# A change to a kernel

A Trainium2 kernel in Tile. Each change is traced through the code before it is run; then its result is given, and at the end why.

## The inputs

The reference program's inputs, by name, type and shape:

~~~text
x: float32 [16, 128, 256]
ctx_512: float32 [16, 128, 128]
itok_BxS2xS_0_7: int32 [16, 128, 128]
L0_attn_W_Q: float32 [16, 256, 64]
L0_attn_b_Q: float32 [16, 64]
L0_attn_W_K: float32 [16, 256, 64]
L0_attn_b_K: float32 [16, 64]
L0_attn_W_V: float32 [16, 256, 64]
L0_attn_b_V: float32 [16, 64]
L0_attn_W_O: float32 [16, 64, 256]
L0_attn_b_O: float32 [256]
L0_xattn_proj_in: float32 [8, 512, 256]
L0_xattn_proj_out: float32 [8, 256, 512]
L0_ffn_router_w: float32 [256, 16]
L0_ffn_wg_r: float32 [16, 256, 64]
L0_ffn_wu_r: float32 [16, 256, 64]
L0_ffn_wd_r: float32 [16, 64, 256]
L0_ffn_wg_s: float32 [2, 256, 128]
L0_ffn_wu_s: float32 [2, 256, 128]
L0_ffn_wd_s: float32 [2, 128, 256]
L1_attn_Wqkv: float32 [256, 768]
L1_attn_Wproj: float32 [256, 256]
L1_attn_bproj: float32 [256]
L1_xattn_Wq: float32 [256, 256]
L1_xattn_bq: float32 [256]
L1_xattn_Wk: float32 [128, 256]
L1_xattn_bk: float32 [256]
L1_xattn_Wv: float32 [128, 256]
L1_xattn_bv: float32 [256]
L1_xattn_Wo: float32 [256, 256]
L1_xattn_bo: float32 [256]
L1_ffn_gate_w: float32 [8, 256]
L1_ffn_gate_b: float32 [8]
L1_ffn_rms_w: float32 [8]
L1_ffn_w1: float32 [8, 256, 512]
L1_ffn_b1: float32 [8, 512]
L1_ffn_w2: float32 [8, 512, 256]
L1_ffn_b2: float32 [8, 256]
~~~

## The kernel

This version passes the check below.

~~~python
from contextlib import ExitStack
import concourse.bass as bass
import concourse.tile as tile
from concourse import mybir
from concourse.masks import make_identity
from concourse._compat import with_exitstack
F32 = mybir.dt.float32
I32 = mybir.dt.int32
AF = mybir.ActivationFunctionType
ALU = mybir.AluOpType
AX = mybir.AxisListType
P = 128
D = 256
KC = D // P
NB = 16
GB = 4
NG = NB // GB
T = GB * P
NH = 16
LAG = 2
EPS = 1e-5
EPS_RMS = 2.0 ** -23
@with_exitstack
def kernel_body(ctx: ExitStack, tc: tile.TileContext, a: dict, out: bass.AP):
    nc = tc.nc
    cp = ctx.enter_context(tc.tile_pool(name="const", bufs=1))
    wp = ctx.enter_context(tc.tile_pool(name="weights", bufs=9))
    xp = ctx.enter_context(tc.tile_pool(name="acts", bufs=5))
    p2 = ctx.enter_context(tc.tile_pool(name="p2", bufs=2))
    p3 = ctx.enter_context(tc.tile_pool(name="p3", bufs=3))
    p4 = ctx.enter_context(tc.tile_pool(name="p4", bufs=4))
    sp = ctx.enter_context(tc.tile_pool(name="small", bufs=4))
    ps = ctx.enter_context(tc.tile_pool(name="psum", bufs=2, space=bass.MemoryType.PSUM))
    def bank(tag):
        return ps.tile([P, T], F32, tag=tag, name=f"ps{tag}")
    def weight(name):
        return wp.tile([P, 2048], F32, tag="w8", name=name)
    def load_x(g):
        x = xp.tile([P, GB, D], F32, tag="x", name="x")
        nc.sync.dma_start(
            out=x, in_=a["x"][g * GB:(g + 1) * GB].rearrange("b p d -> p b d")
        )
        return x
    def load_w(name, *parts):
        w = weight(name)
        views, at = [], 0
        for part in parts:
            p_, r, c = part.shape
            v = w[:, at:at + r * c].rearrange("p (r c) -> p r c", r=r)
            nc.sync.dma_start(out=v, in_=part)
            views.append(v)
            at += r * c
        return views if len(views) > 1 else views[0]
    xs = [load_x(0)]
    wq0 = load_w("wq0", a["L0_attn_W_Q"])
    wk0 = load_w("wk0", a["L0_attn_W_K"])
    wv0 = load_w("wv0", a["L0_attn_W_V"])
    xs += [load_x(g) for g in range(1, NG)]
    wo0 = load_w("wo0", a["L0_attn_W_O"])
    def load_expert0(e):
        return load_w(f"we0_{e}", a["L0_xattn_proj_in"][e], a["L0_xattn_proj_out"][e])
    def load_expert1(e):
        return load_w(f"we1_{e}", a["L1_ffn_w1"][e], a["L1_ffn_w2"][e])
    ident = cp.tile([P, P], F32, tag="ident", name="ident")
    make_identity(nc, ident)
    ones = cp.tile([P, P], F32, tag="ones", name="ones")
    nc.gpsimd.memset(ones, 1.0)
    mhalf = cp.tile([P, GB], F32, tag="mhalf", name="mhalf")
    nc.gpsimd.memset(mhalf, -0.5)
    def keep_where(t, pattern, base, mult, fill):
        nc.gpsimd.affine_select(
            out=t, in_=t, pattern=pattern, compare_op=ALU.is_ge,
            fill=fill, base=base, channel_multiplier=mult,
        )
    def masks(name, fill, width):
        got = []
        for kind, kept, other in (("m", 1.0, 0.0), ("a", 0.0, fill)):
            t = cp.tile([P, P], F32, tag=name + kind, name=name + kind)
            nc.gpsimd.memset(t, kept)
            if width is None:
                keep_where(t, [[-1, P]], 0, 1, other)
            else:
                keep_where(t, [[-1, P]], width, 1, other)
                keep_where(t, [[1, P]], width, -1, other)
            got.append(t)
        return got
    causal = masks("causal", -100000.0, None)
    band = masks("band", -1000000000.0, 8)
    half = cp.tile([P, 2], F32, tag="half", name="half")
    nc.gpsimd.memset(half, 1.0)
    keep_where(half, [[-64, 2]], 0, 1, 0.0)
    keep_where(half, [[64, 2]], 63, -1, 0.0)
    hm = cp.tile([P, 8], F32, tag="hm", name="hm")
    nc.gpsimd.memset(hm, 1.0)
    keep_where(hm, [[-16, 8]], 0, 1, 0.0)
    keep_where(hm, [[16, 8]], 15, -1, 0.0)
    order = cp.tile([P, GB, 16], F32, tag="order", name="order")
    nc.gpsimd.iota(
        order, pattern=[[0, GB], [1, 16]], base=-16, channel_multiplier=0,
        allow_small_or_imprecise_dtypes=True,
    )
    def const(name, shape, src):
        t = cp.tile(shape, F32, tag=name, name=name)
        nc.gpsimd.dma_start(out=t, in_=src)
        return t
    def row(name):
        n = a[name].shape[1]
        return const("r_" + name, [1, n], a[name])
    def spread(name):
        n = a[name].shape[1]
        return const("b_" + name, [P, n], a[name].to_broadcast([P, n]))
    bq0 = const("bq0", [P, 8], a["L0_attn_b_Q"])
    bk0 = const("bk0", [P, 8], a["L0_attn_b_K"])
    bk0h = cp.tile([P, 2, 8], F32, tag="bk0h", name="bk0h")
    for h in range(2):
        nc.vector.tensor_scalar(bk0h[:, h, :], bk0, half[:, h:h + 1], None, ALU.mult)
    bv0 = spread("L0_attn_b_V")
    bo0 = row("L0_attn_b_O")
    ctxs = cp.tile([P, NB, P], F32, tag="ctx", name="ctx")
    nc.gpsimd.dma_start(out=ctxs, in_=a["ctx_512"].rearrange("b k s -> k b s"))
    rw = const("rw", [P, KC, 16], a["L0_ffn_router_w"])
    bp1 = row("L1_attn_bproj")
    bq1 = const("bq1", [P, KC], a["L1_xattn_bq"])
    bk1 = const("bk1", [P, KC], a["L1_xattn_bk"])
    bv1 = spread("L1_xattn_bv")
    bo1 = row("L1_xattn_bo")
    gw = const("gw", [P, KC, 8], a["L1_ffn_gate_w"])
    gb = row("L1_ffn_gate_b")
    rms = spread("L1_ffn_rms_w")
    b1 = const("b1", [P, 32], a["L1_ffn_b1"])
    b2 = const("b2", [8, D], a["L1_ffn_b2"])
    def transposed(x):
        xT = xp.tile([P, KC, T], F32, tag="xT", name="xT")
        for c in range(KC):
            pt = bank("D")
            for b in range(GB):
                nc.tensor.transpose(
                    pt[:, b * P:(b + 1) * P], x[:, b, c * P:(c + 1) * P], ident
                )
            if c == 0:
                nc.vector.tensor_copy(xT[:, c, :], pt)
            else:
                nc.scalar.copy(xT[:, c, :], pt)
        return xT
    class Norm:
        def __init__(self):
            self.r = xp.tile([P, GB, D], F32, tag="x", name="xn")
            self.mv = sp.tile([P, GB, 2], F32, tag="mv", name="mv")
        def add(self, b, x, y, scale=None):
            r = self.r[:, b, :]
            if scale is None:
                nc.vector.tensor_tensor(r, y, x[:, b, :], ALU.add)
            else:
                nc.vector.scalar_tensor_tensor(
                    out=r, in0=y, scalar=scale, in1=x[:, b, :],
                    op0=ALU.mult, op1=ALU.add,
                )
            st = sp.tile([P, 6], F32, tag="st", name="st")
            nc.vector.bn_stats(st, r)
            nc.vector.bn_aggr(self.mv[:, b, :], st)
        def done(self):
            ve = sp.tile([P, GB], F32, tag="ve", name="ve")
            nc.vector.tensor_scalar(ve, self.mv[:, :, 1], EPS, None, ALU.add)
            rstd = sp.tile([P, GB], F32, tag="rstd", name="rstd")
            nc.gpsimd.tensor_tensor(rstd, ve, mhalf, ALU.pow)
            for b in range(GB):
                nc.vector.tensor_scalar(
                    self.r[:, b, :], self.r[:, b, :],
                    self.mv[:, b, 0:1], rstd[:, b:b + 1], ALU.subtract, ALU.mult,
                )
            return self.r
    def project(pt, w, cols, xT):
        for c in range(KC):
            nc.tensor.matmul(
                pt, lhsT=w[:, c, cols], rhs=xT[:, c, :], start=c == 0, stop=c == KC - 1
            )
    def softmax(s, mask):
        if mask is not None:
            sm = p3.tile([P, 4, P], F32, tag="s", name="sm")
            wide = [m.unsqueeze(1).to_broadcast([P, 4, P]) for m in mask]
            nc.vector.tensor_tensor(sm, s, wide[0], ALU.mult)
            nc.gpsimd.tensor_tensor(sm, sm, wide[1], ALU.add)
            s = sm
        nmax = sp.tile([P, 4], F32, tag="nmax", name="nmax")
        nc.vector.tensor_reduce(nmax, s, AX.X, ALU.max, negate=True)
        e = p3.tile([P, 4, P], F32, tag="p", name="e")
        total = sp.tile([P, 4], F32, tag="total", name="total")
        for h in range(4):
            nc.scalar.activation(
                e[:, h, :], s[:, h, :], AF.Exp, bias=nmax[:, h:h + 1],
                accum_out=total[:, h:h + 1],
            )
        inv = sp.tile([P, 4], F32, tag="inv", name="inv")
        nc.vector.reciprocal(inv, total)
        return e, inv
    def attend(z, e, inv, v):
        width = z.shape[2]
        pt = bank("B").rearrange("p (h q) -> p h q", h=4)
        for h in range(4):
            nc.tensor.transpose(pt[:, h, :], e[:, h, :], ident)
        eT = p3.tile([P, 4, P], F32, tag="pt", name="eT")
        nc.scalar.copy(eT, pt)
        n = 4 * width
        pz = bank("D")[:, :n]
        for h in range(4):
            cols = slice(h * width, (h + 1) * width)
            nc.tensor.matmul(pz[:, cols], lhsT=eT[:, h, :], rhs=v[:, cols], start=True, stop=True)
        nc.vector.tensor_tensor(
            z, pz.rearrange("p (h e) -> p h e", h=4),
            inv.unsqueeze(2).to_broadcast([P, 4, width]), ALU.mult,
        )
    def turned(zT, z):
        pt = bank("D")[:, :D].rearrange("p (c q) -> p c q", c=2)
        for c in range(2):
            nc.tensor.transpose(pt[:, c, :], z[:, c * P:(c + 1) * P], ident)
        nc.scalar.copy(zT, pt)
    def pipelined(first, second, units):
        ahead = []
        for u in units:
            ahead.append((u, first(u)))
            if len(ahead) > LAG:
                u0, got = ahead.pop(0)
                second(u0, got)
        for u0, got in ahead:
            second(u0, got)
    def attention0(x, xT):
        norm = Norm()
        qkv = {}
        zT = [None] * 4
        def project_quad(j):
            qT = p2.tile([P, 2, T], F32, tag="qT", name="qT")
            kT = p2.tile([P, 2, 2, T], F32, tag="kT", name="kT")
            v = p2.tile([P, GB, D], F32, tag="v", name="v")
            for i in range(2):
                c = 2 * j + i
                cols = slice(c * P, (c + 1) * P)
                pq = bank("C")
                project(pq, wq0, cols, xT)
                nc.vector.tensor_scalar(
                    qT[:, i, :], pq, bq0[:, c:c + 1], 0.125, ALU.add, ALU.mult
                )
                pk = bank("C")
                project(pk, wk0, cols, xT)
                for h in range(2):
                    nc.scalar.activation(
                        kT[:, i, h, :], pk, AF.Identity,
                        bias=bk0h[:, h, c:c + 1], scale=half[:, h:h + 1],
                    )
            cols = slice(j * D, (j + 1) * D)
            for b in range(0, GB, 2):
                pv = bank("C").rearrange("p (b f) -> p b f", b=2)
                for i in range(2):
                    for c in range(KC):
                        nc.tensor.matmul(
                            pv[:, i, :], lhsT=xT[:, c, (b + i) * P:(b + i + 1) * P],
                            rhs=wv0[:, c, cols], start=c == 0, stop=c == KC - 1,
                        )
                nc.vector.tensor_tensor(
                    v[:, b:b + 2, :], pv,
                    bv0[:, cols].unsqueeze(1).to_broadcast([P, 2, D]), ALU.add,
                )
            qkv[j] = qT, kT, v
        def scores(u):
            j, b = u
            if b == 0:
                project_quad(j)
            qT, kT, _ = qkv[j]
            s = bank("A").rearrange("p (h k) -> p h k", h=4)
            at = slice(b * P, (b + 1) * P)
            for i in range(2):
                nc.tensor.matmul(
                    s[:, 2 * i:2 * i + 2, :], lhsT=qT[:, i, at], rhs=kT[:, i, :, at],
                    start=True, stop=True,
                )
            return softmax(s, causal)
        def values(u, got):
            j, b = u
            z = p2.tile([P, D], F32, tag="z", name="z")
            attend(z.rearrange("p (h e) -> p h e", h=4), *got, qkv[j][2][:, b, :])
            if b == 0:
                zT[j] = p4.tile([P, 2, T], F32, tag="big", name="zT")
            turned(zT[j][:, :, b * P:(b + 1) * P], z)
            if j == 3:
                po = bank("C")[:, :D]
                nc.tensor.matmul(po, lhsT=ones[0:1, :], rhs=bo0, start=True, stop=False)
                for c in range(8):
                    nc.tensor.matmul(
                        po, lhsT=zT[c // 2][:, c % 2, b * P:(b + 1) * P], rhs=wo0[:, c, :],
                        start=False, stop=c == 7,
                    )
                norm.add(b, x, po)
        pipelined(scores, values, [(j, b) for j in range(4) for b in range(GB)])
        return norm.done()
    def attention16(x, qT, kT, v, wo, bo, mask):
        norm = Norm()
        zs = {}
        blocks = {}
        def scores(u):
            b, j = u
            at = slice(b * P, (b + 1) * P)
            if j % 2 == 0:
                kb = p4.tile([P, 8, P], F32, tag="big", name="kb")
                nc.gpsimd.tensor_tensor(
                    kb, kT[:, j // 2, at].unsqueeze(1).to_broadcast([P, 8, P]),
                    hm.unsqueeze(2).to_broadcast([P, 8, P]), ALU.mult,
                )
                blocks[b, j // 2] = kb
            kb = blocks[b, j // 2]
            s = bank("A")
            nc.tensor.matmul(
                s, lhsT=qT[:, j // 2, at],
                rhs=kb[:, (j % 2) * 4:(j % 2) * 4 + 4, :].rearrange("p h k -> p (h k)"),
                start=True, stop=True,
            )
            return softmax(s.rearrange("p (h k) -> p h k", h=4), mask)
        def values(u, got):
            b, j = u
            if j == 0:
                zs[b] = p2.tile([P, D], F32, tag="z", name="z")
            cols = slice(j * 64, (j + 1) * 64)
            attend(zs[b][:, cols].rearrange("p (h e) -> p h e", h=4), *got, v[:, b, cols])
            if j == 3:
                zT = p3.tile([P, 2, P], F32, tag="pt", name="zT16")
                turned(zT, zs[b])
                po = bank("C")[:, :D]
                nc.tensor.matmul(po, lhsT=ones[0:1, :], rhs=bo, start=True, stop=False)
                for c in range(KC):
                    nc.tensor.matmul(
                        po, lhsT=zT[:, c, :], rhs=wo[:, c, :], start=False, stop=c == KC - 1
                    )
                norm.add(b, x, po)
        pipelined(scores, values, [(b, j) for b in range(GB) for j in range(4)])
        return norm.done()
    def queries16(xT, w, bias):
        qT = p2.tile([P, KC, T], F32, tag="qT", name="qT")
        for c in range(KC):
            pq = bank("C")
            project(pq, w, slice(c * P, (c + 1) * P), xT)
            if bias is None:
                nc.vector.tensor_scalar(qT[:, c, :], pq, 0.25, None, ALU.mult)
            else:
                nc.vector.tensor_scalar(
                    qT[:, c, :], pq, bias[:, c:c + 1], 0.25, ALU.add, ALU.mult
                )
        return qT
    def attention1(x, xT):
        wqkv, wo = w_attn1
        qT = queries16(xT, wqkv, None)
        kT = p2.tile([P, KC, T], F32, tag="kT", name="kT")
        for c in range(KC):
            pk = bank("C")
            project(pk, wqkv, slice(D + c * P, D + (c + 1) * P), xT)
            nc.scalar.copy(kT[:, c, :], pk)
        v = p2.tile([P, GB, D], F32, tag="v", name="v")
        for b in range(0, GB, 2):
            pv = bank("C").rearrange("p (b f) -> p b f", b=2)
            for i in range(2):
                for c in range(KC):
                    nc.tensor.matmul(
                        pv[:, i, :], lhsT=xT[:, c, (b + i) * P:(b + i + 1) * P],
                        rhs=wqkv[:, c, 2 * D:3 * D], start=c == 0, stop=c == KC - 1,
                    )
            nc.scalar.copy(v[:, b:b + 2, :], pv)
        return attention16(x, qT, kT, v, wo, bp1, band)
    def cross1(x, xT, g):
        wq, wk, wv, wo = w_cross1
        qT = queries16(xT, wq, bq1)
        pc = bank("D")
        for b in range(GB):
            nc.tensor.transpose(pc[:, b * P:(b + 1) * P], ctxs[:, g * GB + b, :], ident)
        cT = p3.tile([P, T], F32, tag="s", name="cT")
        nc.vector.tensor_copy(cT, pc)
        kT = p2.tile([P, KC, T], F32, tag="kT", name="kT")
        for c in range(KC):
            pk = bank("C")
            nc.tensor.matmul(
                pk, lhsT=wk[:, 0, c * P:(c + 1) * P], rhs=cT, start=True, stop=True
            )
            nc.scalar.activation(kT[:, c, :], pk, AF.Identity, bias=bk1[:, c:c + 1])
        v = p2.tile([P, GB, D], F32, tag="v", name="v")
        for b in range(0, GB, 2):
            pv = bank("C").rearrange("p (b f) -> p b f", b=2)
            for i in range(2):
                nc.tensor.matmul(
                    pv[:, i, :], lhsT=cT[:, (b + i) * P:(b + i + 1) * P], rhs=wv[:, 0, :],
                    start=True, stop=True,
                )
            nc.vector.tensor_tensor(
                v[:, b:b + 2, :], pv, bv1.unsqueeze(1).to_broadcast([P, 2, D]), ALU.add
            )
        return attention16(x, qT, kT, v, wo, bo1, None)
    def accumulate(hidden, down, n, start=None):
        acc = [bank(t)[:, :D] for t in "AABB"]
        if start is not None:
            for b in range(GB):
                start(acc[b])
        held = hidden(0)
        for i in range(n):
            ahead = hidden(i + 1) if i + 1 < n else None
            for b in range(GB):
                nc.tensor.matmul(
                    acc[b], lhsT=held[:, b * P:(b + 1) * P], rhs=down(i),
                    start=i == 0 and start is None, stop=i == n - 1,
                )
            held = ahead
        return acc
    def ensemble0(x, xT, g):
        it = p2.tile([P, GB, P], I32, tag="v", name="it")
        nc.sync.dma_start(
            out=it, in_=a["itok_BxS2xS_0_7"][g * GB:(g + 1) * GB].rearrange("b k s -> k b s")
        )
        cx = ctxs[:, g * GB:(g + 1) * GB, :].rearrange("p b s -> p (b s)")
        gates = {}
        def gate(e):
            chose = p3.tile([P, T], F32, tag="s", name="chose")
            nc.vector.scalar_tensor_tensor(
                out=chose, in0=it.rearrange("p b s -> p (b s)"), scalar=float(e), in1=cx,
                op0=ALU.is_equal, op1=ALU.mult,
            )
            pg = bank("D")
            nc.tensor.matmul(pg, lhsT=ones, rhs=chose, start=True, stop=True)
            gt = p3.tile([P, T], F32, tag="p", name="gt")
            nc.scalar.copy(gt, pg)
            return gt
        def hidden(i):
            e, c = divmod(i, 4)
            if i == 0:
                gates[0] = gate(0)
            if c == 1 and e < 7:
                gates[e + 1] = gate(e + 1)
            ph = bank("C")
            project(ph, w_exp0[e][0], slice(c * P, (c + 1) * P), xT)
            hT = p3.tile([P, T], F32, tag="pt", name="hT")
            nc.vector.scalar_tensor_tensor(
                out=hT, in0=ph, scalar=0.0, in1=gates[e], op0=ALU.max, op1=ALU.mult
            )
            return hT
        acc = accumulate(hidden, lambda i: w_exp0[i // 4][1][:, i % 4, :], 32)
        norm = Norm()
        for b in range(GB):
            norm.add(b, x, acc[b])
        return norm.done()
    def small(tag, n=16):
        return p2.tile([P, GB, n], F32, tag=tag, name=tag)
    def narrow(tag):
        return p2.tile([P, GB], F32, tag=tag, name=tag)
    def wide(t, n):
        return t.unsqueeze(2).to_broadcast([P, GB, n])
    def spreader():
        sel = p4.tile([16, 1024], F32, tag="big", name="sel")
        nc.gpsimd.memset(sel, 1.0)
        keep_where(sel, [[1, 1024]], 0, -64, 0.0)
        keep_where(sel, [[-1, 1024]], 63, 64, 0.0)
        return sel
    def route(xT):
        pl = bank("D")[:, :GB * 16].rearrange("p (b e) -> p b e", b=GB)
        for b in range(GB):
            for c in range(KC):
                nc.tensor.matmul(
                    pl[:, b, :], lhsT=xT[:, c, b * P:(b + 1) * P], rhs=rw[:, c, :],
                    start=c == 0, stop=c == KC - 1,
                )
        nm = narrow("r_nm")
        nc.vector.tensor_reduce(nm, pl, AX.X, ALU.max, negate=True)
        pr = small("r_p")
        nc.vector.tensor_tensor(pr, pl, wide(nm, 16), ALU.add)
        nc.scalar.activation(pr, pr, AF.Exp)
        tot = narrow("r_t")
        nc.vector.tensor_reduce(tot, pr, AX.X, ALU.add)
        nc.vector.reciprocal(tot, tot)
        nc.vector.tensor_tensor(pr, pr, wide(tot, 16), ALU.mult)
        def best(p, k):
            m = narrow(f"r_m{k}")
            nc.vector.tensor_reduce(m, p, AX.X, ALU.max)
            at = small(f"r_at{k}")
            nc.vector.tensor_tensor(at, p, wide(m, 16), ALU.is_equal)
            nc.vector.tensor_tensor(at, at, order, ALU.mult)
            first = narrow(f"r_f{k}")
            nc.vector.tensor_reduce(first, at, AX.X, ALU.min)
            one = small(f"r_o{k}")
            nc.vector.tensor_tensor(one, at, wide(first, 16), ALU.is_equal)
            return m, one
        m1, o1 = best(pr, 1)
        rest = small("r_rest")
        nc.vector.scalar_tensor_tensor(
            out=rest, in0=o1, scalar=-2.0, in1=pr, op0=ALU.mult, op1=ALU.add
        )
        m2, o2 = best(rest, 2)
        den = narrow("r_den")
        nc.vector.tensor_tensor(den, m1, m2, ALU.add)
        nc.vector.tensor_scalar(den, den, 1e-9, None, ALU.add)
        nc.vector.reciprocal(den, den)
        for m, o in ((m1, o1), (m2, o2)):
            nc.vector.tensor_tensor(m, m, den, ALU.mult)
            nc.vector.tensor_tensor(o, o, wide(m, 16), ALU.mult)
        nc.vector.tensor_tensor(o1, o1, o2, ALU.add)
        pt = bank("D")[0:16, :]
        for b in range(GB):
            nc.tensor.transpose(pt[:, b * P:(b + 1) * P], o1[:, b, :], ident)
        comb = p2.tile([16, T], F32, tag="qT", name="comb")
        nc.vector.tensor_copy(comb, pt)
        return comb
    def experts0(x, xT):
        wgr, wur, wdr = w_ffn0
        wgs, wus, wds = w_shared0
        comb = route(xT)
        def hidden(i):
            shared = i < 2
            j = i if shared else i - 2
            cols = slice(j * P, (j + 1) * P)
            pg = bank("C")
            project(pg, wgs if shared else wgr, cols, xT)
            pu = bank("D")
            project(pu, wus if shared else wur, cols, xT)
            sg = p3.tile([P, T], F32, tag="s", name="sg")
            nc.scalar.activation(sg, pg, AF.Silu)
            hT = p3.tile([P, T], F32, tag="pt", name="hT")
            if shared:
                nc.vector.tensor_tensor(hT, sg, pu, ALU.mult)
            else:
                pc = bank("C")
                nc.tensor.matmul(pc, lhsT=sel[:, cols], rhs=comb, start=True, stop=True)
                gu = p3.tile([P, T], F32, tag="p", name="gu")
                nc.vector.tensor_tensor(gu, sg, pu, ALU.mult)
                nc.vector.tensor_tensor(hT, gu, pc, ALU.mult)
            return hT
        acc = accumulate(hidden, lambda i: wds[:, i, :] if i < 2 else wdr[:, i - 2, :], 10)
        norm = Norm()
        for b in range(GB):
            norm.add(b, x, acc[b])
        return norm.done()
    def gate1(xT):
        pl = bank("D")[:, :GB * 8].rearrange("p (b e) -> p b e", b=GB)
        for b in range(GB):
            nc.tensor.matmul(pl[:, b, :], lhsT=ones[0:1, :], rhs=gb, start=True, stop=False)
            for c in range(KC):
                nc.tensor.matmul(
                    pl[:, b, :], lhsT=xT[:, c, b * P:(b + 1) * P], rhs=gw[:, c, :],
                    start=False, stop=c == KC - 1,
                )
        lo = small("g_l", 8)
        nc.vector.tensor_copy(lo, pl)
        sq = small("g_s", 8)
        nc.vector.tensor_tensor(sq, lo, lo, ALU.mult)
        ms = narrow("g_ms")
        nc.vector.tensor_reduce(ms, sq, AX.X, ALU.add)
        nc.vector.tensor_scalar(ms, ms, 0.125, EPS_RMS, ALU.mult, ALU.add)
        rs = narrow("g_rs")
        nc.gpsimd.tensor_tensor(rs, ms, mhalf, ALU.pow)
        nc.vector.tensor_tensor(lo, lo, wide(rs, 8), ALU.mult)
        nc.vector.tensor_tensor(
            lo, lo, rms.unsqueeze(1).to_broadcast([P, GB, 8]), ALU.mult
        )
        nm = narrow("g_nm")
        nc.vector.tensor_reduce(nm, lo, AX.X, ALU.max, negate=True)
        nc.vector.tensor_tensor(lo, lo, wide(nm, 8), ALU.add)
        nc.scalar.activation(lo, lo, AF.Exp, scale=2.0)
        g = narrow("g_g")
        nc.vector.tensor_reduce(g, lo, AX.X, ALU.add)
        nc.vector.reciprocal(g, g)
        den = narrow("g_d")
        nc.vector.tensor_scalar(den, g, 1e-6, None, ALU.add)
        nc.vector.reciprocal(den, den)
        nc.vector.tensor_tensor(g, g, den, ALU.mult)
        return g
    def experts1(x, xT):
        ng = gate1(xT)
        def hidden(i):
            e, c = divmod(i, 4)
            ph = bank("C")
            project(ph, w_exp1[e][0], slice(c * P, (c + 1) * P), xT)
            hT = p3.tile([P, T], F32, tag="pt", name="hT")
            nc.scalar.activation(hT, ph, AF.Gelu, bias=b1[:, i:i + 1])
            return hT
        def biases(acc):
            nc.tensor.matmul(acc, lhsT=ones[0:8, :], rhs=b2, start=True, stop=False)
        acc = accumulate(hidden, lambda i: w_exp1[i // 4][1][:, i % 4, :], 32, biases)
        norm = Norm()
        for b in range(GB):
            norm.add(b, x, acc[b], ng[:, b:b + 1])
        return norm.done()
    def layer(f, xs, xTs, last=False):
        ys, yTs = [], []
        for g in range(NG):
            y = f(xs[g], xTs[g], g)
            ys.append(y)
            if last:
                nc.sync.dma_start(
                    out=out[g * GB:(g + 1) * GB].rearrange("b p d -> p b d"), in_=y
                )
            else:
                yTs.append(transposed(y))
        return ys, yTs
    w_exp0 = [load_expert0(e) for e in range(5)]
    xTs = [transposed(x) for x in xs]
    xs, xTs = layer(lambda x, xT, g: attention0(x, xT), xs, xTs)
    w_exp0 += [load_expert0(e) for e in range(5, 8)]
    w_ffn0 = [load_w("wgr", a["L0_ffn_wg_r"])]
    xs, xTs = layer(ensemble0, xs, xTs)
    w_ffn0 += [load_w("wur", a["L0_ffn_wu_r"]), load_w("wdr", a["L0_ffn_wd_r"])]
    w_shared0 = load_w("ws", a["L0_ffn_wg_s"], a["L0_ffn_wu_s"], a["L0_ffn_wd_s"])
    w_attn1 = load_w("wa1", a["L1_attn_Wqkv"], a["L1_attn_Wproj"])
    w_cross1 = load_w(
        "wx1", a["L1_xattn_Wq"], a["L1_xattn_Wk"], a["L1_xattn_Wv"], a["L1_xattn_Wo"]
    )
    w_exp1 = [load_expert1(e) for e in range(3)]
    sel = spreader()
    xs, xTs = layer(lambda x, xT, g: experts0(x, xT), xs, xTs)
    w_exp1 += [load_expert1(e) for e in range(3, 7)]
    xs, xTs = layer(lambda x, xT, g: attention1(x, xT), xs, xTs)
    w_exp1.append(load_expert1(7))
    xs, xTs = layer(cross1, xs, xTs)
    layer(lambda x, xT, g: experts1(x, xT), xs, xTs, last=True)
def _layouts(inputs):
    import numpy as np
    v = {k: np.asarray(t) for k, t in inputs.items()}
    def chunks(w):
        *lead, k, n = w.shape
        w = w.reshape(*lead, k // P, P, n)
        return np.swapaxes(w, -3, -2)
    def heads(w):
        return np.transpose(w, (1, 0, 2)).reshape(w.shape[1], -1)
    o = {k: v[k] for k in ("x", "ctx_512", "itok_BxS2xS_0_7")}
    for k in ("W_Q", "W_K", "W_V"):
        o[f"L0_attn_{k}"] = chunks(heads(v[f"L0_attn_{k}"]))
    o["L0_attn_W_O"] = chunks(v["L0_attn_W_O"].reshape(-1, D))
    for k in ("b_Q", "b_K"):
        o[f"L0_attn_{k}"] = v[f"L0_attn_{k}"].reshape(8, P).T
    o["L0_attn_b_V"] = v["L0_attn_b_V"].reshape(1, -1)
    o["L0_attn_b_O"] = v["L0_attn_b_O"].reshape(1, -1)
    for k in ("proj_in", "proj_out"):
        o[f"L0_xattn_{k}"] = chunks(np.swapaxes(v[f"L0_xattn_{k}"], 1, 2))
    o["L0_ffn_router_w"] = chunks(v["L0_ffn_router_w"])
    for k in ("wg_r", "wu_r", "wg_s", "wu_s"):
        o[f"L0_ffn_{k}"] = chunks(heads(v[f"L0_ffn_{k}"]))
    for k in ("wd_r", "wd_s"):
        o[f"L0_ffn_{k}"] = chunks(v[f"L0_ffn_{k}"].reshape(-1, D))
    o["L1_attn_Wqkv"] = chunks(v["L1_attn_Wqkv"])
    o["L1_attn_Wproj"] = chunks(v["L1_attn_Wproj"])
    o["L1_attn_bproj"] = v["L1_attn_bproj"].reshape(1, -1)
    for k in ("Wq", "Wk", "Wv"):
        o[f"L1_xattn_{k}"] = chunks(v[f"L1_xattn_{k}"])
    o["L1_xattn_Wo"] = chunks(v["L1_xattn_Wo"])
    for k in ("bq", "bk"):
        o[f"L1_xattn_{k}"] = v[f"L1_xattn_{k}"].reshape(KC, P).T
    for k in ("bv", "bo"):
        o[f"L1_xattn_{k}"] = v[f"L1_xattn_{k}"].reshape(1, -1)
    o["L1_ffn_gate_w"] = chunks(v["L1_ffn_gate_w"].T)
    for k in ("gate_b", "rms_w"):
        o[f"L1_ffn_{k}"] = v[f"L1_ffn_{k}"].reshape(1, -1)
    for k in ("w1", "w2"):
        o[f"L1_ffn_{k}"] = chunks(v[f"L1_ffn_{k}"])
    o["L1_ffn_b1"] = v["L1_ffn_b1"].reshape(32, P).T
    o["L1_ffn_b2"] = v["L1_ffn_b2"]
    return {k: np.ascontiguousarray(t) for k, t in o.items()}
def kernel(**inputs):
    import concourse.bacc as _bacc
    from concourse.bass_utils import run_bass_kernel_spmd as _run
    nc = _bacc.Bacc("TRN2", target_bir_lowering=False, num_devices=1)
    arrays, args = {}, {}
    for name, t in _layouts(inputs).items():
        arrays[f"in_{name}"] = t
        args[name] = nc.dram_tensor(
            f"in_{name}", t.shape, mybir.dt.from_np(t.dtype), kind="ExternalInput"
        ).ap()
    out = nc.dram_tensor("out_0", (NB, P, D), F32, kind="ExternalOutput").ap()
    with tile.TileContext(nc) as tc:
        kernel_body(tc, args, out)
    r = _run(nc, [arrays], core_ids=[0])
    return r.results[0]["out_0"]
~~~

## The check

Each version is built for the chip and then run in the instruction-level simulator with its race detector on. The run must end, and the outputs must be finite and agree with the reference within bounds. A version can fail by a data race, a semaphore race, a deadlock, NaN or inf, wrong values, a read of memory that it has not written, or a refusal by the build. The simulator fills memory that was never written with NaN and refuses most reads of bytes that still belong to an earlier tile. Tile gives a tile its slot at its first write; tiles of one tag take their slots in the order in which the code first writes them, while other ready work may be reordered; a deadlock over slots is found when the kernel is built. The race detector takes semaphore waits and drains, with what follows from them, as order. Queue order serves between TensorE's matmuls and transposes, except in the row-tile case below; on another engine it does not order a compute instruction's write after an earlier compute instruction's read, whatever the distance. It also counts as data races, when nothing orders them, two engines on one PSUM bank and 32-partition quadrant, reads included; two matmuls from different row tiles of one tiling mode into one bank and quadrant; and two Pool instructions in which different Q7 cores both read or both write the same 16 partitions, the cores being counted from each operand's start partition. A wait on an engine's compute instruction covers its earlier compute instructions. Most reads of SBUF or PSUM bytes last written under another tensor's name are refused, padding included.

## Change 1, to the kernel above

~~~diff
--- before.py
+++ after.py
@@ -24,25 +24,22 @@
 def kernel_body(ctx: ExitStack, tc: tile.TileContext, a: dict, out: bass.AP):
     nc = tc.nc
     cp = ctx.enter_context(tc.tile_pool(name="const", bufs=1))
-    wp = ctx.enter_context(tc.tile_pool(name="weights", bufs=9))
+    wp = ctx.enter_context(tc.tile_pool(name="weights", bufs=3))
     xp = ctx.enter_context(tc.tile_pool(name="acts", bufs=5))
     p2 = ctx.enter_context(tc.tile_pool(name="p2", bufs=2))
     p3 = ctx.enter_context(tc.tile_pool(name="p3", bufs=3))
-    p4 = ctx.enter_context(tc.tile_pool(name="p4", bufs=4))
     sp = ctx.enter_context(tc.tile_pool(name="small", bufs=4))
     ps = ctx.enter_context(tc.tile_pool(name="psum", bufs=2, space=bass.MemoryType.PSUM))
     def bank(tag):
         return ps.tile([P, T], F32, tag=tag, name=f"ps{tag}")
-    def weight(name):
-        return wp.tile([P, 2048], F32, tag="w8", name=name)
     def load_x(g):
         x = xp.tile([P, GB, D], F32, tag="x", name="x")
         nc.sync.dma_start(
             out=x, in_=a["x"][g * GB:(g + 1) * GB].rearrange("b p d -> p b d")
         )
         return x
-    def load_w(name, *parts):
-        w = weight(name)
+    def load_w(pool, name, *parts):
+        w = pool.tile([P, 2048], F32, tag=pool.name, name=name)
         views, at = [], 0
         for part in parts:
             p_, r, c = part.shape
@@ -51,16 +48,21 @@
             views.append(v)
             at += r * c
         return views if len(views) > 1 else views[0]
+    first = ExitStack()
+    f1 = first.enter_context(tc.tile_pool(name="first1", bufs=4))
+    f3 = first.enter_context(tc.tile_pool(name="first3", bufs=1))
+    fz = first.enter_context(tc.tile_pool(name="firstz", bufs=4))
+    f2 = first.enter_context(tc.tile_pool(name="first2", bufs=2))
     xs = [load_x(0)]
-    wq0 = load_w("wq0", a["L0_attn_W_Q"])
-    wk0 = load_w("wk0", a["L0_attn_W_K"])
-    wv0 = load_w("wv0", a["L0_attn_W_V"])
+    wq0 = load_w(f1, "wq0", a["L0_attn_W_Q"])
+    wk0 = load_w(f1, "wk0", a["L0_attn_W_K"])
+    wv0 = load_w(f1, "wv0", a["L0_attn_W_V"])
     xs += [load_x(g) for g in range(1, NG)]
-    wo0 = load_w("wo0", a["L0_attn_W_O"])
+    wo0 = load_w(f1, "wo0", a["L0_attn_W_O"])
     def load_expert0(e):
-        return load_w(f"we0_{e}", a["L0_xattn_proj_in"][e], a["L0_xattn_proj_out"][e])
+        return load_w(wp, f"we0_{e}", a["L0_xattn_proj_in"][e], a["L0_xattn_proj_out"][e])
     def load_expert1(e):
-        return load_w(f"we1_{e}", a["L1_ffn_w1"][e], a["L1_ffn_w2"][e])
+        return load_w(wp, f"we1_{e}", a["L1_ffn_w1"][e], a["L1_ffn_w2"][e])
     ident = cp.tile([P, P], F32, tag="ident", name="ident")
     make_identity(nc, ident)
     ones = cp.tile([P, P], F32, tag="ones", name="ones")
@@ -99,23 +101,23 @@
         order, pattern=[[0, GB], [1, 16]], base=-16, channel_multiplier=0,
         allow_small_or_imprecise_dtypes=True,
     )
-    def const(name, shape, src):
-        t = cp.tile(shape, F32, tag=name, name=name)
+    def const(name, shape, src, pool=None):
+        t = (pool or cp).tile(shape, F32, tag=name, name=name)
         nc.gpsimd.dma_start(out=t, in_=src)
         return t
-    def row(name):
+    def row(name, pool=None):
         n = a[name].shape[1]
-        return const("r_" + name, [1, n], a[name])
-    def spread(name):
+        return const("r_" + name, [1, n], a[name], pool)
+    def spread(name, pool=None):
         n = a[name].shape[1]
-        return const("b_" + name, [P, n], a[name].to_broadcast([P, n]))
+        return const("b_" + name, [P, n], a[name].to_broadcast([P, n]), pool)
     bq0 = const("bq0", [P, 8], a["L0_attn_b_Q"])
     bk0 = const("bk0", [P, 8], a["L0_attn_b_K"])
     bk0h = cp.tile([P, 2, 8], F32, tag="bk0h", name="bk0h")
     for h in range(2):
         nc.vector.tensor_scalar(bk0h[:, h, :], bk0, half[:, h:h + 1], None, ALU.mult)
-    bv0 = spread("L0_attn_b_V")
-    bo0 = row("L0_attn_b_O")
+    bv0 = spread("L0_attn_b_V", f3)
+    bo0 = row("L0_attn_b_O", f3)
     ctxs = cp.tile([P, NB, P], F32, tag="ctx", name="ctx")
     nc.gpsimd.dma_start(out=ctxs, in_=a["ctx_512"].rearrange("b k s -> k b s"))
     rw = const("rw", [P, KC, 16], a["L0_ffn_router_w"])
@@ -132,7 +134,7 @@
     def transposed(x):
         xT = xp.tile([P, KC, T], F32, tag="xT", name="xT")
         for c in range(KC):
-            pt = bank("D")
+            pt = bank("O")
             for b in range(GB):
                 nc.tensor.transpose(
                     pt[:, b * P:(b + 1) * P], x[:, b, c * P:(c + 1) * P], ident
@@ -195,13 +197,13 @@
         return e, inv
     def attend(z, e, inv, v):
         width = z.shape[2]
-        pt = bank("B").rearrange("p (h q) -> p h q", h=4)
+        pt = bank("O").rearrange("p (h q) -> p h q", h=4)
         for h in range(4):
             nc.tensor.transpose(pt[:, h, :], e[:, h, :], ident)
         eT = p3.tile([P, 4, P], F32, tag="pt", name="eT")
         nc.scalar.copy(eT, pt)
         n = 4 * width
-        pz = bank("D")[:, :n]
+        pz = bank("O")[:, :n]
         for h in range(4):
             cols = slice(h * width, (h + 1) * width)
             nc.tensor.matmul(pz[:, cols], lhsT=eT[:, h, :], rhs=v[:, cols], start=True, stop=True)
@@ -210,7 +212,7 @@
             inv.unsqueeze(2).to_broadcast([P, 4, width]), ALU.mult,
         )
     def turned(zT, z):
-        pt = bank("D")[:, :D].rearrange("p (c q) -> p c q", c=2)
+        pt = bank("O")[:, :D].rearrange("p (c q) -> p c q", c=2)
         for c in range(2):
             nc.tensor.transpose(pt[:, c, :], z[:, c * P:(c + 1) * P], ident)
         nc.scalar.copy(zT, pt)
@@ -229,17 +231,17 @@
         zT = [None] * 4
         def project_quad(j):
             qT = p2.tile([P, 2, T], F32, tag="qT", name="qT")
-            kT = p2.tile([P, 2, 2, T], F32, tag="kT", name="kT")
+            kT = f2.tile([P, 2, 2, T], F32, tag="kT", name="kT")
             v = p2.tile([P, GB, D], F32, tag="v", name="v")
             for i in range(2):
                 c = 2 * j + i
                 cols = slice(c * P, (c + 1) * P)
-                pq = bank("C")
+                pq = bank("O")
                 project(pq, wq0, cols, xT)
                 nc.vector.tensor_scalar(
                     qT[:, i, :], pq, bq0[:, c:c + 1], 0.125, ALU.add, ALU.mult
                 )
-                pk = bank("C")
+                pk = bank("O")
                 project(pk, wk0, cols, xT)
                 for h in range(2):
                     nc.scalar.activation(
@@ -248,7 +250,7 @@
                     )
             cols = slice(j * D, (j + 1) * D)
             for b in range(0, GB, 2):
-                pv = bank("C").rearrange("p (b f) -> p b f", b=2)
+                pv = bank("O").rearrange("p (b f) -> p b f", b=2)
                 for i in range(2):
                     for c in range(KC):
                         nc.tensor.matmul(
@@ -265,7 +267,7 @@
             if b == 0:
                 project_quad(j)
             qT, kT, _ = qkv[j]
-            s = bank("A").rearrange("p (h k) -> p h k", h=4)
+            s = bank("S").rearrange("p (h k) -> p h k", h=4)
             at = slice(b * P, (b + 1) * P)
             for i in range(2):
                 nc.tensor.matmul(
@@ -278,10 +280,10 @@
             z = p2.tile([P, D], F32, tag="z", name="z")
             attend(z.rearrange("p (h e) -> p h e", h=4), *got, qkv[j][2][:, b, :])
             if b == 0:
-                zT[j] = p4.tile([P, 2, T], F32, tag="big", name="zT")
+                zT[j] = fz.tile([P, 2, T], F32, tag="zT", name="zT")
             turned(zT[j][:, :, b * P:(b + 1) * P], z)
             if j == 3:
-                po = bank("C")[:, :D]
+                po = bank("O")[:, :D]
                 nc.tensor.matmul(po, lhsT=ones[0:1, :], rhs=bo0, start=True, stop=False)
                 for c in range(8):
                     nc.tensor.matmul(
@@ -299,14 +301,14 @@
             b, j = u
             at = slice(b * P, (b + 1) * P)
             if j % 2 == 0:
-                kb = p4.tile([P, 8, P], F32, tag="big", name="kb")
+                kb = later["p3"].tile([P, 8, P], F32, tag="kb", name="kb")
                 nc.gpsimd.tensor_tensor(
                     kb, kT[:, j // 2, at].unsqueeze(1).to_broadcast([P, 8, P]),
                     hm.unsqueeze(2).to_broadcast([P, 8, P]), ALU.mult,
                 )
                 blocks[b, j // 2] = kb
             kb = blocks[b, j // 2]
-            s = bank("A")
+            s = bank("S")
             nc.tensor.matmul(
                 s, lhsT=qT[:, j // 2, at],
                 rhs=kb[:, (j % 2) * 4:(j % 2) * 4 + 4, :].rearrange("p h k -> p (h k)"),
@@ -322,7 +324,7 @@
             if j == 3:
                 zT = p3.tile([P, 2, P], F32, tag="pt", name="zT16")
                 turned(zT, zs[b])
-                po = bank("C")[:, :D]
+                po = bank("O")[:, :D]
                 nc.tensor.matmul(po, lhsT=ones[0:1, :], rhs=bo, start=True, stop=False)
                 for c in range(KC):
                     nc.tensor.matmul(
@@ -334,7 +336,7 @@
     def queries16(xT, w, bias):
         qT = p2.tile([P, KC, T], F32, tag="qT", name="qT")
         for c in range(KC):
-            pq = bank("C")
+            pq = bank("O")
             project(pq, w, slice(c * P, (c + 1) * P), xT)
             if bias is None:
                 nc.vector.tensor_scalar(qT[:, c, :], pq, 0.25, None, ALU.mult)
@@ -346,14 +348,14 @@
     def attention1(x, xT):
         wqkv, wo = w_attn1
         qT = queries16(xT, wqkv, None)
-        kT = p2.tile([P, KC, T], F32, tag="kT", name="kT")
+        kT = later["p2"].tile([P, KC, T], F32, tag="kT16", name="kT")
         for c in range(KC):
-            pk = bank("C")
+            pk = bank("O")
             project(pk, wqkv, slice(D + c * P, D + (c + 1) * P), xT)
             nc.scalar.copy(kT[:, c, :], pk)
         v = p2.tile([P, GB, D], F32, tag="v", name="v")
         for b in range(0, GB, 2):
-            pv = bank("C").rearrange("p (b f) -> p b f", b=2)
+            pv = bank("O").rearrange("p (b f) -> p b f", b=2)
             for i in range(2):
                 for c in range(KC):
                     nc.tensor.matmul(
@@ -365,21 +367,21 @@
     def cross1(x, xT, g):
         wq, wk, wv, wo = w_cross1
         qT = queries16(xT, wq, bq1)
-        pc = bank("D")
+        pc = bank("O")
         for b in range(GB):
             nc.tensor.transpose(pc[:, b * P:(b + 1) * P], ctxs[:, g * GB + b, :], ident)
         cT = p3.tile([P, T], F32, tag="s", name="cT")
         nc.vector.tensor_copy(cT, pc)
-        kT = p2.tile([P, KC, T], F32, tag="kT", name="kT")
+        kT = later["p2"].tile([P, KC, T], F32, tag="kT16", name="kT")
         for c in range(KC):
-            pk = bank("C")
+            pk = bank("O")
             nc.tensor.matmul(
                 pk, lhsT=wk[:, 0, c * P:(c + 1) * P], rhs=cT, start=True, stop=True
             )
             nc.scalar.activation(kT[:, c, :], pk, AF.Identity, bias=bk1[:, c:c + 1])
         v = p2.tile([P, GB, D], F32, tag="v", name="v")
         for b in range(0, GB, 2):
-            pv = bank("C").rearrange("p (b f) -> p b f", b=2)
+            pv = bank("O").rearrange("p (b f) -> p b f", b=2)
             for i in range(2):
                 nc.tensor.matmul(
                     pv[:, i, :], lhsT=cT[:, (b + i) * P:(b + i + 1) * P], rhs=wv[:, 0, :],
@@ -390,47 +392,54 @@
             )
         return attention16(x, qT, kT, v, wo, bo1, None)
     def accumulate(hidden, down, n, start=None):
-        acc = [bank(t)[:, :D] for t in "AABB"]
+        sums = [bank("M").rearrange("p (b d) -> p b d", b=2) for _ in range(2)]
+        acc = [sums[b // 2][:, b % 2, :] for b in range(GB)]
         if start is not None:
-            for b in range(GB):
-                start(acc[b])
+            for t in sums:
+                start(t)
         held = hidden(0)
         for i in range(n):
             ahead = hidden(i + 1) if i + 1 < n else None
             for b in range(GB):
-                nc.tensor.matmul(
+                got = nc.tensor.matmul(
                     acc[b], lhsT=held[:, b * P:(b + 1) * P], rhs=down(i),
-                    start=i == 0 and start is None, stop=i == n - 1,
-                )
+                    start=i == 0 and start is None and b % 2 == 0, stop=i == n - 1,
+                    skip_group_check=True,
+                )
+                if i == 0 and start is None:
+                    tc.keep_in_program_order(got)
             held = ahead
         return acc
     def ensemble0(x, xT, g):
-        it = p2.tile([P, GB, P], I32, tag="v", name="it")
+        it = f3.tile([P, GB, P], I32, tag="it", name="it")
         nc.sync.dma_start(
             out=it, in_=a["itok_BxS2xS_0_7"][g * GB:(g + 1) * GB].rearrange("b k s -> k b s")
         )
         cx = ctxs[:, g * GB:(g + 1) * GB, :].rearrange("p b s -> p (b s)")
         gates = {}
+        w_exp0 = {}
         def gate(e):
-            chose = p3.tile([P, T], F32, tag="s", name="chose")
+            chose = f2.tile([P, T], F32, tag="chose", name="chose")
             nc.vector.scalar_tensor_tensor(
                 out=chose, in0=it.rearrange("p b s -> p (b s)"), scalar=float(e), in1=cx,
                 op0=ALU.is_equal, op1=ALU.mult,
             )
-            pg = bank("D")
+            pg = bank("H")
             nc.tensor.matmul(pg, lhsT=ones, rhs=chose, start=True, stop=True)
-            gt = p3.tile([P, T], F32, tag="p", name="gt")
+            gt = f2.tile([P, T], F32, tag="gt", name="gt")
             nc.scalar.copy(gt, pg)
             return gt
         def hidden(i):
             e, c = divmod(i, 4)
+            if c == 0:
+                w_exp0[e] = load_expert0(e)
             if i == 0:
                 gates[0] = gate(0)
             if c == 1 and e < 7:
                 gates[e + 1] = gate(e + 1)
-            ph = bank("C")
+            ph = bank("H")
             project(ph, w_exp0[e][0], slice(c * P, (c + 1) * P), xT)
-            hT = p3.tile([P, T], F32, tag="pt", name="hT")
+            hT = p3.tile([P, T], F32, tag="hT", name="hT")
             nc.vector.scalar_tensor_tensor(
                 out=hT, in0=ph, scalar=0.0, in1=gates[e], op0=ALU.max, op1=ALU.mult
             )
@@ -447,13 +456,13 @@
     def wide(t, n):
         return t.unsqueeze(2).to_broadcast([P, GB, n])
     def spreader():
-        sel = p4.tile([16, 1024], F32, tag="big", name="sel")
+        sel = later["p1"].tile([16, 1024], F32, tag="sel", name="sel")
         nc.gpsimd.memset(sel, 1.0)
         keep_where(sel, [[1, 1024]], 0, -64, 0.0)
         keep_where(sel, [[-1, 1024]], 63, 64, 0.0)
         return sel
     def route(xT):
-        pl = bank("D")[:, :GB * 16].rearrange("p (b e) -> p b e", b=GB)
+        pl = bank("O")[:, :GB * 16].rearrange("p (b e) -> p b e", b=GB)
         for b in range(GB):
             for c in range(KC):
                 nc.tensor.matmul(
@@ -494,10 +503,10 @@
             nc.vector.tensor_tensor(m, m, den, ALU.mult)
             nc.vector.tensor_tensor(o, o, wide(m, 16), ALU.mult)
         nc.vector.tensor_tensor(o1, o1, o2, ALU.add)
-        pt = bank("D")[0:16, :]
+        pt = bank("O")[0:16, :]
         for b in range(GB):
             nc.tensor.transpose(pt[:, b * P:(b + 1) * P], o1[:, b, :], ident)
-        comb = p2.tile([16, T], F32, tag="qT", name="comb")
+        comb = later["p1"].tile([16, T], F32, tag="comb", name="comb")
         nc.vector.tensor_copy(comb, pt)
         return comb
     def experts0(x, xT):
@@ -508,19 +517,19 @@
             shared = i < 2
             j = i if shared else i - 2
             cols = slice(j * P, (j + 1) * P)
-            pg = bank("C")
+            pg = bank("H")
             project(pg, wgs if shared else wgr, cols, xT)
-            pu = bank("D")
+            pu = bank("H")
             project(pu, wus if shared else wur, cols, xT)
-            sg = p3.tile([P, T], F32, tag="s", name="sg")
+            sg = later["p2"].tile([P, T], F32, tag="sg", name="sg")
             nc.scalar.activation(sg, pg, AF.Silu)
-            hT = p3.tile([P, T], F32, tag="pt", name="hT")
+            hT = p3.tile([P, T], F32, tag="hT", name="hT")
             if shared:
                 nc.vector.tensor_tensor(hT, sg, pu, ALU.mult)
             else:
-                pc = bank("C")
+                pc = bank("H")
                 nc.tensor.matmul(pc, lhsT=sel[:, cols], rhs=comb, start=True, stop=True)
-                gu = p3.tile([P, T], F32, tag="p", name="gu")
+                gu = later["p1"].tile([P, T], F32, tag="gu", name="gu")
                 nc.vector.tensor_tensor(gu, sg, pu, ALU.mult)
                 nc.vector.tensor_tensor(hT, gu, pc, ALU.mult)
             return hT
@@ -530,7 +539,7 @@
             norm.add(b, x, acc[b])
         return norm.done()
     def gate1(xT):
-        pl = bank("D")[:, :GB * 8].rearrange("p (b e) -> p b e", b=GB)
+        pl = bank("O")[:, :GB * 8].rearrange("p (b e) -> p b e", b=GB)
         for b in range(GB):
             nc.tensor.matmul(pl[:, b, :], lhsT=ones[0:1, :], rhs=gb, start=True, stop=False)
             for c in range(KC):
@@ -565,52 +574,69 @@
         return g
     def experts1(x, xT):
         ng = gate1(xT)
+        w_exp1 = {}
         def hidden(i):
             e, c = divmod(i, 4)
-            ph = bank("C")
+            if c == 0:
+                w_exp1[e] = load_expert1(e)
+            ph = bank("H")
             project(ph, w_exp1[e][0], slice(c * P, (c + 1) * P), xT)
-            hT = p3.tile([P, T], F32, tag="pt", name="hT")
+            hT = p3.tile([P, T], F32, tag="hT", name="hT")
             nc.scalar.activation(hT, ph, AF.Gelu, bias=b1[:, i:i + 1])
             return hT
         def biases(acc):
-            nc.tensor.matmul(acc, lhsT=ones[0:8, :], rhs=b2, start=True, stop=False)
+            nc.tensor.matmul(
+                acc, lhsT=ones[0:8, :], rhs=b2.unsqueeze(1).to_broadcast([8, 2, D]),
+                start=True, stop=False, skip_group_check=True,
+            )
         acc = accumulate(hidden, lambda i: w_exp1[i // 4][1][:, i % 4, :], 32, biases)
         norm = Norm()
         for b in range(GB):
             norm.add(b, x, acc[b], ng[:, b:b + 1])
         return norm.done()
-    def layer(f, xs, xTs, last=False):
-        ys, yTs = [], []
-        for g in range(NG):
-            y = f(xs[g], xTs[g], g)
-            ys.append(y)
-            if last:
-                nc.sync.dma_start(
-                    out=out[g * GB:(g + 1) * GB].rearrange("b p d -> p b d"), in_=y
-                )
-            else:
-                yTs.append(transposed(y))
-        return ys, yTs
-    w_exp0 = [load_expert0(e) for e in range(5)]
     xTs = [transposed(x) for x in xs]
-    xs, xTs = layer(lambda x, xT, g: attention0(x, xT), xs, xTs)
-    w_exp0 += [load_expert0(e) for e in range(5, 8)]
-    w_ffn0 = [load_w("wgr", a["L0_ffn_wg_r"])]
-    xs, xTs = layer(ensemble0, xs, xTs)
-    w_ffn0 += [load_w("wur", a["L0_ffn_wu_r"]), load_w("wdr", a["L0_ffn_wd_r"])]
-    w_shared0 = load_w("ws", a["L0_ffn_wg_s"], a["L0_ffn_wu_s"], a["L0_ffn_wd_s"])
-    w_attn1 = load_w("wa1", a["L1_attn_Wqkv"], a["L1_attn_Wproj"])
+    later = {}
+    def run(layer, g, last=False):
+        y = layer(xs[g], xTs[g], g)
+        if last:
+            nc.sync.dma_start(
+                out=out[g * GB:(g + 1) * GB].rearrange("b p d -> p b d"), in_=y
+            )
+        else:
+            xs[g], xTs[g] = y, transposed(y)
+    def a0(x, xT, g):
+        return attention0(x, xT)
+    def f0(x, xT, g):
+        return experts0(x, xT)
+    def a1(x, xT, g):
+        return attention1(x, xT)
+    def e1(x, xT, g):
+        return experts1(x, xT)
+    for g in range(NG):
+        run(a0, g)
+    for g in range(NG):
+        run(ensemble0, g)
+    first.close()
+    f4 = ctx.enter_context(tc.tile_pool(name="later4", bufs=4, reuse_waits="tile"))
+    later["p1"] = ctx.enter_context(tc.tile_pool(name="later1", bufs=1, reuse_waits="tile"))
+    later["p3"] = ctx.enter_context(tc.tile_pool(name="later3", bufs=3, reuse_waits="tile"))
+    later["p2"] = ctx.enter_context(tc.tile_pool(name="later2", bufs=2, reuse_waits="tile"))
+    w_ffn0 = [
+        load_w(f4, n, a[f"L0_ffn_{n}"]) for n in ("wg_r", "wu_r", "wd_r")
+    ]
+    w_shared0 = load_w(f4, "ws", a["L0_ffn_wg_s"], a["L0_ffn_wu_s"], a["L0_ffn_wd_s"])
+    f5 = ctx.enter_context(tc.tile_pool(name="later5", bufs=2, reuse_waits="tile"))
+    w_attn1 = load_w(f5, "wa1", a["L1_attn_Wqkv"], a["L1_attn_Wproj"])
     w_cross1 = load_w(
-        "wx1", a["L1_xattn_Wq"], a["L1_xattn_Wk"], a["L1_xattn_Wv"], a["L1_xattn_Wo"]
+        f5, "wx1", a["L1_xattn_Wq"], a["L1_xattn_Wk"], a["L1_xattn_Wv"], a["L1_xattn_Wo"]
     )
-    w_exp1 = [load_expert1(e) for e in range(3)]
     sel = spreader()
-    xs, xTs = layer(lambda x, xT, g: experts0(x, xT), xs, xTs)
-    w_exp1 += [load_expert1(e) for e in range(3, 7)]
-    xs, xTs = layer(lambda x, xT, g: attention1(x, xT), xs, xTs)
-    w_exp1.append(load_expert1(7))
-    xs, xTs = layer(cross1, xs, xTs)
-    layer(lambda x, xT, g: experts1(x, xT), xs, xTs, last=True)
+    order_of = [
+        (f0, 0), (f0, 1), (a1, 0), (f0, 2), (a1, 1), (f0, 3), (cross1, 0), (a1, 2),
+        (cross1, 1), (e1, 0), (a1, 3), (cross1, 2), (e1, 1), (cross1, 3), (e1, 2), (e1, 3),
+    ]
+    for layer, g in order_of:
+        run(layer, g, layer is e1)
 def _layouts(inputs):
     import numpy as np
     v = {k: np.asarray(t) for k, t in inputs.items()}
~~~

### Trace

**Step 1, the diff in order.**
- `wp` goes from 9 bufs to 3 and `p4` goes. `load_w` takes a pool and tags by `pool.name`.
- New pools under `first`: `f1` (4), `f3` (1), `fz` (4), `f2` (2). They hold the layer-0 attention weights, `bv0`, `bo0`, `it`, `zT`, `kT`, `chose` and `gt`.
- PSUM tags A, B, C, D become O (short uses), S (scores), M (sums), H (hidden), two bufs each.
- `kb`, `kT16`, `sel`, `comb`, `sg`, `gu` move to `later[...]`. `hT` gets its own tag in `p3`.
- `accumulate` packs two `[P, 256]` sums per bank. Only even `b` starts, with `keep_in_program_order`. The bias is one 512-column matmul.
- Expert weights load inside `hidden`. `first.close()` comes before the `later` pools, and `order_of` interleaves the layers.

**Step 2, PSUM count and slots.** Four tags with two bufs of 2 KiB make 8 banks, exactly PSUM. In `experts0.hidden` the order on H is `pg`, `pu`, `pc`. `pc` needs the bank of `pg`, freed by the `Silu` activation, which needs nothing later. The next `pg` needs `pu` freed by `gu`, which reads only `sg` and `pu`. In `attend`, `pt` is freed by `eT`, then `pz` by the multiply. `turned` and `po` follow, and no O tile stays open while another O tile is required. S holds `s` only until its reads in `softmax`. M is held by two sums and freed by `norm.add`.

**Step 3, do two sums in one bank destroy each other?** At i=0 without `start`: b=0 has start true, clears the whole bank's bits and writes columns 0-255. b=1 has start false, finds clear bits in columns 256-511 and overwrites. b=2 and b=3 do the same in the other bank. The Trainium skill's PSUM page allows exactly this: the flag only on the first matmul issued in the bank, with disjoint columns. The danger is b=1 issued before b=0; `tc.keep_in_program_order(got)` on all four covers it. At i=1 and i=9 or 31 no start is set, so each adds to its own columns.

**Step 4, the bias form.** `start(t)` runs on two tiles of `[P, 2, 256]`. `rhs` is `[8, 2, 256]`, `lhsT` is `[8, 128]`, and the output is 512 fp32, one bank. It sets every bit. Then `start is None` is false, so no later matmul clears. Each overlaps the bias output and is ordered after it. Values are `b2` in both halves, as required.

**Step 5, a bank conflict at the end?** `norm.add(0)` reads columns 0-255 while the last matmul of b=1 may write the same bank. Both halves are views of one tile, and Tile serialises two engines on one bank of one tensor. That closes the conflict the packing invites.

**Step 6, streamed weights.** `hidden(0)` loads e=0. `hidden(4)` loads e=1 while `down(3)` still reads e=0, so two of three slots are live. At i=28 it is e=6 and e=7. `w_exp0` and `w_exp1` are dictionaries local to each layer, filled at `c == 0` before `project` and before the lambda reads them. `gates[e + 1]` is made at c=1 with `gates[e]` live: two `gt` slots. e+2 comes only after hidden 4e+3. `hT` keeps held and ahead, with three slots.

**Step 7, activations under the new order.** Four x tiles are live, plus one new: five slots. At `(f0, 2)` the new x needs a slot while tile g=2 is still read by `norm.add`. A rotation by five would give tile 15 the slot of tile 10, its own input, and lock. Slots however come from the free pool: group 0's tile was released by `(a1, 0)`. Every release needed lies earlier in program order. xT behaves alike. In `order_of`, each g meets f0, a1, cross1, e1 in that order: g=0 at positions 0, 2, 6, 9; g=3 at 5, 10, 13, 15. `cross1` gets g through `layer(xs[g], xTs[g], g)`.

**Step 8, one-buffer tiles.** `it` for g+1 waits for the last `chose` of g. `comb` for the next group waits for the last `pc`; the O bank held by its transpose is not wanted by that work. `gu` is consumed at once. `zT` has four slots, all freed by the last `po` of the group. `kb` has three and is read only in `scores`.

**Step 9, space in bytes per partition.** Const 16,288. `wp` 24,576. `xp` 40,960. `p2`: 8,192 + 2,048 + 8,192 + 3,072 + 512 + 768 = 22,784. `p3`: 4 tags × 6,144 = 24,576. `sp` 896. Base: 130,080.
First: 32,768 + 7,168 + 16,384 + 24,576 = 80,896, total 210,976.
Later: 32,768 + 8,192 + 12,288 + 12,288 + 16,384 = 81,920, total 212,000.
About 212,800 bytes can be used, so about 800 bytes remain. Any scratch inside `make_identity` is not printed.

**Step 10, reused bytes.** The `first` pools were opened last and close before the `later` ones open, so stacking holds. Offsets: `f4` 0-32,768 lies on `f1`, last read in attention0. `p1` lies on `bv0`, `bo0`, `it` and the start of `fz`. `f5` 65,536-81,920 lies on `kT`, `chose`, `gt`, read until the last `ensemble0`. The new pools carry `reuse_waits="tile"`, whose name says waits against each earlier tile; its code is not printed. The writers of the new names come first: `memset` fills `sel` before `affine_select` and the matmuls, `tensor_copy` fills `comb`, DMAs fill each weight view, and both c halves fill `kT16`. No read reaches unwritten bytes.

**Step 11, names and Pool work.** The local `first` in `best` and the parameter of `pipelined` do not touch the outer stack. `weight` and `p4` have no remaining use. `w_ffn0` order wg, wu, wd fits the unpacking. `later` is filled before any layer that reads it runs. Pool operands still start at partition 0 and none is in PSUM.

**Step 12, weighing.** No traced step ends in a fault. The riskiest access is the unflagged i=0 write for odd b into a shared bank, closed by `tc.keep_in_program_order(got)`. Next come the margin of about 800 bytes and the reuse of `first` memory. The forecast is a pass, with the build's space check the main remaining doubt.

Verdict before the run: it passes the check (chance of passing: 81 in 100).

### Result

The version passed the check. It also gave the right result on a Trainium2 chip.

## Why change 1 passed

A near version deadlocked:

~~~text
DeadlockException: Deadlock detected!
Tile we0_3_3407 (needed by I-3408, InstDMACopy from kernel.py::48) is waiting for a slot of tag 'weights' of pool 'weights' (bufs=3); all of that tag's slots are held by we0_0_3270, we0_1_3317, we0_2_3362.
Tile it_4072 (needed by I-4073, InstDMACopy from kernel.py::415) is waiting for a slot of tag 'it' (without tag= or offset=, a tile's tag is its name) of pool 'first2' (bufs=2); all of that tag's slots are held by it_3266, it_3669.
[cut]
~~~

From that version to this one:

~~~diff
--- before.py
+++ after.py
@@ -29,5 +29,4 @@
     p2 = ctx.enter_context(tc.tile_pool(name="p2", bufs=2))
     p3 = ctx.enter_context(tc.tile_pool(name="p3", bufs=3))
-    p4 = ctx.enter_context(tc.tile_pool(name="p4", bufs=3))
     sp = ctx.enter_context(tc.tile_pool(name="small", bufs=4))
     ps = ctx.enter_context(tc.tile_pool(name="psum", bufs=2, space=bass.MemoryType.PSUM))
@@ -53,4 +52,5 @@
     f1 = first.enter_context(tc.tile_pool(name="first1", bufs=4))
     f3 = first.enter_context(tc.tile_pool(name="first3", bufs=1))
+    fz = first.enter_context(tc.tile_pool(name="firstz", bufs=4))
     f2 = first.enter_context(tc.tile_pool(name="first2", bufs=2))
     xs = [load_x(0)]
@@ -281,5 +281,5 @@
             attend(z.rearrange("p (h e) -> p h e", h=4), *got, qkv[j][2][:, b, :])
             if b == 0:
-                zT[j] = p4.tile([P, 2, T], F32, tag="big", name="zT")
+                zT[j] = fz.tile([P, 2, T], F32, tag="zT", name="zT")
             turned(zT[j][:, :, b * P:(b + 1) * P], z)
             if j == 3:
@@ -302,5 +302,5 @@
             at = slice(b * P, (b + 1) * P)
             if j % 2 == 0:
-                kb = p4.tile([P, 8, P], F32, tag="big", name="kb")
+                kb = later["p3"].tile([P, 8, P], F32, tag="kb", name="kb")
                 nc.gpsimd.tensor_tensor(
                     kb, kT[:, j // 2, at].unsqueeze(1).to_broadcast([P, 8, P]),
@@ -412,5 +412,5 @@
         return acc
     def ensemble0(x, xT, g):
-        it = f2.tile([P, GB, P], I32, tag="it", name="it")
+        it = f3.tile([P, GB, P], I32, tag="it", name="it")
         nc.sync.dma_start(
             out=it, in_=a["itok_BxS2xS_0_7"][g * GB:(g + 1) * GB].rearrange("b k s -> k b s")
@@ -620,4 +620,5 @@
     f4 = ctx.enter_context(tc.tile_pool(name="later4", bufs=4, reuse_waits="tile"))
     later["p1"] = ctx.enter_context(tc.tile_pool(name="later1", bufs=1, reuse_waits="tile"))
+    later["p3"] = ctx.enter_context(tc.tile_pool(name="later3", bufs=3, reuse_waits="tile"))
     later["p2"] = ctx.enter_context(tc.tile_pool(name="later2", bufs=2, reuse_waits="tile"))
     w_ffn0 = [
~~~

The place that could most easily have broken is `zT` in `attention0`. For j = 3 and each b, the `po` chain reads `zT[c // 2]` for c = 0 to 7, so all four tiles are live together. `zT[3]` is first written at u = (3, 0), before any of those chains can finish. It therefore needs a fourth slot, and `fz` with `bufs=4` gives it. The unchanged kernel had the same cover from `p4` with `bufs=4`.

The near version kept `zT` in `p4` with `bufs=3`. `zT[0]` to `zT[2]` hold the three slots until the last `po` of the group. That `po` also needs `zT[3]`, so the first group locks.

The printed message does not name that tile; its tail is cut. It names `we0_3_3407`, waiting on `we0_0_3270`, `we0_1_3317` and `we0_2_3362`, and `it_4072`, waiting on `it_3266` and `it_3669`. These are likely downstream: `ensemble0` needs outputs of `attention0` that never come, so its tiles stay held.

The rule comes from the code's count, with the check's statements that a tile takes its slot at first write and that the build finds slot deadlocks. The passing version still has `bufs=3` on `wp`, and has one `it` slot instead of two, so neither count is the root. The near version's deadlock was found at build, so nothing of it reached a chip.

The trace in hindsight. Step 8 touches the deciding place with "`zT` has four slots, all freed by the last `po` of the group", but it does not say that all four are needed at once, so three would lock. The sums of step 9 recount to 210,976 and 212,000 bytes with small tiles padded to 32 bytes, leaving about 800 of about 212,800. The result settles that the build accepts this space, including whatever `make_identity` takes. Step 3 rested on `tc.keep_in_program_order`, step 5 on Tile's bank tracking and step 10 on `reuse_waits="tile"`, whose code is not printed; the pass shows no fault there in this kernel. The separate chip run gave the right result. Step 7's free-pool reading of the five x slots fits the build's success.

To carry over. When tiles that are collected in a list move to another pool or `bufs` changes, count how many are read together by the last consumer and compare that with the slots of their tag. In a slot deadlock message, look upstream of the named tiles for the first chain that cannot finish, above all when the message is cut.
